# A change to a kernel

A Trainium2 kernel in raw Bass. Each change is traced through the code before it is run; then its result is given, and at the end why.

## The inputs

From the reference program:

~~~python
kernel_name = 'mk_xattn_ffn_d1_seqx_r8_38d9ca'
~~~

The reference program's inputs, by name, type and shape:

~~~text
x: float32 [8, 256, 256]
ctx_2048: float32 [8, 1601, 256]
L0_xattn_W_fc: float32 [256, 256]
L0_xattn_b_fc: float32 [256]
L0_xattn_W_q: float32 [256, 256]
L0_xattn_b_q: float32 [256]
L0_xattn_W_k: float32 [256, 256]
L0_xattn_b_k: float32 [256]
L0_xattn_W_v: float32 [256, 256, 1, 1]
L0_xattn_b_v: float32 [256]
L0_ffn_gate_w: float32 [256, 8]
L0_ffn_base_gate_up: float32 [256, 1024]
L0_ffn_base_down: float32 [512, 256]
L0_ffn_expert_gate_up: float32 [8, 256, 1024]
L0_ffn_expert_down: float32 [8, 512, 256]
~~~

## The kernel

This version passes the check below. Parts that the changes do not touch are left out, as marked.

~~~python
from contextlib import ExitStack
import concourse.bass as bass
from concourse import mybir
F32 = mybir.dt.float32
F32R = mybir.dt.float32r
I32 = mybir.dt.int32
U32 = mybir.dt.uint32
ALU = mybir.AluOpType
ACT = mybir.ActivationFunctionType
AX = mybir.AxisListType
P = 128
B = 8
NQ = 256
NK = 1601
D = 256
# ... lines 16 to 21 left out
KT = -(-NK // P)
GROUPS = 4
GP = PAIRS // GROUPS
GQ = 2 * GP * QT
PHASES = B * GROUPS
# ... lines 27 to 29 left out
CHUNKS = [(0, 384, 0), (384, 384, 0), (768, 384, 0), (1151, 450, 1)]
CW = max(w for _, w, _ in CHUNKS)
CP = -(-CW // 8) * 8
CT = 4
VALUE_STORES = 2 * len(CHUNKS) + 1
RANGES = [(0, 402), (402, 400), (802, 400), (NK - 400, 400)]
SCORES = len(RANGES) * GQ
BANKS = 3
def key_rows(kt):
    return min(P, NK - kt * P)
def chunk_tiles(c):
    last = KT if c == len(CHUNKS) - 1 else 3 * c + 3
    return [(kt, kt * P - CHUNKS[c][0], key_rows(kt)) for kt in range(3 * c, last)]
# ... lines 43 to 51 stand in the diff
    ["S", "S", "0 xfc"],
    ["S", "S"],
    ["1 xp", "S", "1 xres", "V 2", "V 3", "V 4", "V 5", "tm", "S"],
    ["S", "S"],
# ... lines 56 to 63 stand in the diff
def phase_items():
    items, n = [], AHEAD
    for step in STEP:
        row = []
        for text in step:
            words = text.split()
            g = int(words.pop(0)) if words[0].isdigit() else None
            kind, arg = words[0], int(words[1]) if len(words) > 1 else 0
            if kind == "S":
                kind, arg = ("S1", n) if n < SCORES else ("S2", n - SCORES)
                n += 1
            row.append((g, kind, arg))
        items.append(row)
    assert n == SCORES + AHEAD, n
    return items
ITEMS = phase_items()
NO_BANK = ("chi", "fhi", "xchi", "V", "prev", "accout", "stat", "norm")
def active(b, g, kind):
    p = GROUPS * b + g
    if kind in ("f", "chi", "fhi"):
        return p + 6 < PHASES
    if kind in ("p", "v"):
        return p + 5 < PHASES
    if kind in ("S1", "tm"):
        return p + 1 < PHASES
    if kind == "S2":
        return p + 2 < PHASES
    if kind[0] == "x":
        return b + 1 < B
    if kind in ("stat", "norm"):
        return b > 0
    if kind in ("out", "prev", "accout"):
# ... lines 96 to 104 stand in the diff
       ("f", 2, 0), ("f", 2, 1), ("chi", 3, 0), ("p", 1, 0), ("p", 1, 1), ("v", 1, 0), ("v", 1, 1), ("fhi", 2, 0),
       ("f", 3, 0), ("f", 3, 1), ("chi", 4, 0), ("p", 2, 0), ("p", 2, 1), ("v", 2, 0), ("v", 2, 1), ("fhi", 3, 0)]
PRE += [("f", 4, 0), ("S", 0, 0), ("f", 4, 1), ("chi", 5, 0), ("S", 0, 1), ("p", 3, 0), ("S", 0, 2), ("p", 3, 1),
        ("S", 0, 3), ("v", 3, 0), ("S", 0, 4), ("v", 3, 1), ("fhi", 4, 0), ("S", 0, 5), ("S", 0, 6), ("S", 0, 7)]
PRE += [("f", 5, 0), ("S", 0, 8), ("f", 5, 1), ("S", 0, 9), ("p", 4, 0), ("S", 0, 10), ("p", 4, 1), ("S", 0, 11),
        ("v", 4, 0), ("S", 0, 12), ("v", 4, 1), ("fhi", 5, 0), ("S", 0, 13), ("S", 0, 14), ("S", 0, 15)]
PRE += [("S", 1, n) for n in range(AHEAD - 3)] + [("S", 0, n) for n in range(2 * GQ, SCORES)]
PRE += [("S", 1, AHEAD - 3), ("S", 1, AHEAD - 2), ("tm", 0, 0), ("S", 1, AHEAD - 1)]
FIRST_CHUNKS = 5
# ... lines 114 to 127 left out
for _b in range(B):
    for _g in range(GROUPS):
# ... lines 130 to 150 left out
def attention(nc, t, k, x, ctx_t, x1, rows_at, gate_w, gate_up, down, w_at, slot_x, sums):
# ... lines 152 to 154 left out
    with ExitStack() as ctx:
        def sb(name, shape, dt):
            return ctx.enter_context(nc.sbuf_tensor(name, shape, dt))
        def sem(name):
            return ctx.enter_context(nc.semaphore(name))
# ... lines 160 to 172 left out
        st = [ctx.enter_context(nc.psum_tensor(f"st{i}", [P, 4 * NQ], F32)) for i in range(2)]
# ... lines 174 to 186 left out
        kst_in = [sem(f"kst_in{g}") for g in range(GROUPS)]
        qst_in = [sem(f"qst_in{g}") for g in range(GROUPS)]
        v_in = [sem(f"v_in{g}") for g in range(GROUPS)]
# ... lines 190 to 212 left out
        rows_out = sem("rows_out")
# ... lines 214 to 237 left out
        def after(eng, s, value):
            if known(value):
                eng.wait_ge(s, value)
# ... lines 241 to 244 left out
        def bank_free(eng, u):
            after(eng, side_free[u.bank], u.free())
# ... lines 247 to 294 left out
        def pe_val(pe, u, q, c, i):
            pe.wait_ge(lo_f, q + 1)
            bank_free(pe, u)
            for j, (_, o, rows) in enumerate(chunk_tiles(c)[2 * i:2 * i + 2]):
                n = 0
                for k in range(KC):
                    for a, wt in ((fhi, t.whi), (fhi, t.wlo), (flo, t.whi)):
                        mm = pe.matmul(side[u.bank][0:rows, j * D:(j + 1) * D], a[:, k, o:o + rows], wt[:, 2, k, :],
# ... lines 303 to 325 left out
        def pe_transposed_scores(pe, p, g, s):
            if s == 0:
                pe.wait_ge(row_in, 16 * (p + 1))
            after(pe, exp_done, KT * p + s - 1)
            rows, into = key_rows(s), st[(KT * g + s) % 2]
            for i in range(GP):
                mm = pe.matmul(into[0:rows, i * 2 * NQ:(i + 1) * 2 * NQ],
                               t.kst[0:97, GP * g + i, s * P:s * P + rows],
                               t.qst[0:97, GP * g + i, :], start=True, stop=True)
            mm.then_inc(st_full, 1)
        def pe_values(pe, p, b, g, kt):
            rows = key_rows(kt)
            pe.wait_ge(exp_done, KT * p + kt + 1)
            if kt == 0:
                pe.wait_ge(v_in[g], 32 * (b + 1))
                after(pe, acc_out, p)
            for j in range(4):
                mm = pe.matmul(acc[32 * j:32 * j + 32, 0:NQ], t.v[0:rows, g, kt, VS * j:VS * j + 32],
                               prob[0:rows, kt, j * NQ:(j + 1) * NQ], start=(kt == 0), stop=(kt == KT - 1))
# ... lines 345 to 369 left out
        def act_turned_rows(act, u, b):
            unit_full(act, u)
            after(act, rows_lo, b)
            turned = side[u.bank][:, :].rearrange("p (c n) -> p c n", c=KC)
            act.activation(k.xh[:, :, b * NQ:(b + 1) * NQ], turned, ACT.Copy)
            act.activation(k.xt[:, :, :], turned, ACT.Copy).then_inc(side_free[u.bank], 1)
        def act_turned_last(act, u):
            unit_full(act, u)
            act.activation(k.xh[:, :, N - NQ:N], side[u.bank][:, :].rearrange("p (c n) -> p c n", c=KC), ACT.Copy)\
               .then_inc(last_hi, 1)
        def act_gate_high(act):
            act.wait_ge(gate_in, 16)
            act.activation(k.gwh[:, :, :], k.gw[:, :, :], ACT.Copy).then_inc(gate_hi_done, 1)
        def act_gate(act, u, b):
            unit_full(act, u)
            act.activation(k.lt[:, b * NQ:(b + 1) * NQ], side[u.bank][0:E, 0:NQ], ACT.Copy)\
               .then_inc(side_free[u.bank], 1)
        def act_exp(act, p, g, s):
            rows = key_rows(s)
            act.wait_ge(st_full, KT * p + s + 1)
            after(act, pv_done, KT * (p - 1) + s + 1)
            act.activation(prob[0:rows, s, :], st[(KT * g + s) % 2][0:rows, :], ACT.Exp,
                           scale=float(DH) ** -0.5).then_inc(exp_done, 1)
        def act_turned_x(act, u, b, k):
            unit_full(act, u)
            after(act, xlo_done, b)
            act.activation(xr[:, k, :], side[u.bank][:, 0:NQ], ACT.Copy).then_inc(side_free[u.bank], 1)
        def act_high_x(act, u_turn):
            for u in u_turn:
                unit_out(act, u)
            act.activation(xhi[:, :, :], xr[:, :, :], ACT.Copy).then_inc(xhi_done, 1)
# ... lines 401 to 406 left out
        def act_proj_x(act, u, b):
            unit_full(act, u)
            after(act, q_out, 16 * b)
# ... lines 410 to 413 left out
        def act_chunk_high(act, q, c):
            w = CHUNKS[c][1]
            act.wait_ge(raw_in, 16 * (q + 1))
            act.activation(chi[:, :, 0:w], raw[:, :, 0:w], ACT.Copy).then_inc(hi_c, 1)
        def act_fc(act, u, q, c, m):
            w = CHUNKS[c][1]
            unit_full(act, u)
            after(act, lo_f, q)
            act.activation(fc[:, m, 0:w], side[u.bank][:, 0:w], ACT.Relu, bias=t.bias[:, 0, m:m + 1])\
               .then_inc(side_free[u.bank], 1)
        def act_fc_high(act, u_fc, c):
# ... lines 425 to 427 left out
            act.activation(fhi[:, :, 0:w], fc[:, :, 0:w], ACT.Copy).then_inc(hi_f, 1)
        def act_proj(act, u, q, c, m):
            w = CHUNKS[c][1]
            unit_full(act, u)
            after(act, parts_out, 32 * q)
            act.activation(parts[:, 0, m, 0:w], side[u.bank][:, 0:w], ACT.Identity, bias=t.bias[:, 2, m:m + 1])\
               .then_inc(phi_done, 1)
        def act_val(act, u, b, c, i):
            tiles = chunk_tiles(c)[2 * i:2 * i + 2]
            unit_full(act, u)
            after(act, v_out, 16 * (VALUE_STORES * b + 2 * c))
            same = len(tiles) == 2 and tiles[1][2] == P
            for j, k in [(0, 2)] if same else [(j, 1) for j in range(len(tiles))]:
                rows = tiles[j][2]
                dst = vst[0:rows, 2 * i + j:2 * i + j + k, :].rearrange("p k (h s) -> p k h s", s=VS)
                op = act.activation(dst[:, :, :, 0:DH], side[u.bank][0:rows, j * D:(j + k) * D]
                                    .rearrange("p (k h s) -> p k h s", k=k, s=DH), ACT.Copy)
            op.then_inc(side_free[u.bank], 1)
        def act_max_row(act, u, p):
            unit_full(act, u)
            after(act, row_in, 16 * p)
            act.activation(mrow[:, :], side[u.bank][0:GQ, 0:P], ACT.Copy, scale=-1.0)\
               .then_inc(side_free[u.bank], 1)
        def dve_statistics(dve, b):
            dve.wait_ge(x1_ready, GROUPS * (b + 1))
# ... lines 453 to 472 left out
        def dve_normalise_x(dve, b):
            dve.wait_ge(xin_in, 16 * (b + 1))
            after(dve, rows_out, 16 * (b - 2))
            for q in range(QT):
                mean, rstd = k.mv[:, bass.ds(QT * b + q, 1), 0], k.rstd[:, bass.ds(QT * b + q, 1)]
# ... lines 478 to 485 left out
        def dve_resid_x(dve, u, b):
            unit_full(dve, u)
            after(dve, res_in, b)
# ... lines 489 to 496 left out
        def dve_score(dve, u, p, n):
            r, hq = divmod(n, GQ)
            if n == 0:
                after(dve, mx_done, p - 1)
# ... lines 501 to 507 left out
        def dve_acc_out(dve, p):
            dve.wait_ge(pv_done, KT * (p + 1))
            after(dve, x1_ready, p)
            dve.tensor_copy(accsb[:, :], acc[:, 0:NQ]).then_inc(acc_out, 1)
        def dve_out(dve, u, p, b, g):
# ... lines 513 to 516 left out
            dve.tensor_tensor(att, o[:, :, :, 0:DH], rec[:, :, :].unsqueeze(3).broadcast_to([P, QT, 4, DH]),
# ... lines 518 to 537 left out
        def pool_residual(pool, b, u_resid):
            after(pool, x1_out, 16 * b)
            after(pool, rows_done, QT * b)
            unit_out(pool, u_resid)
            for q in range(QT):
                op = pool.tensor_tensor(res[:, q, :], resx[:, q, :], t.bv[:, :], ALU.add)
            op.then_inc(res_in, 1)
# ... lines 545 to 550 left out
        def pool_rows_rstd(pool, b):
            pool.wait_ge(ln_done, 5 * (b + 1))
            q = slice(QT * b, QT * (b + 1))
            pool.tensor_tensor(k.rstd[:, q], t.vare[:, q], t.half[:, q], ALU.pow).then_inc(ln_rstd, 1)
        def pool_load_rows(pool, b):
            pool.wait_ge(rows_out, 16 * (b + 1))
# ... lines 557 to 566 left out
        def pool_empty_slots(pool, p):
# ... lines 568 to 570 left out
            pool.dma_start(slot_x.rearrange("(t p) r -> p t r", p=P)[:, SLOT_PART * p:SLOT_PART * (p + 1), :],
                           t.empty[:, :].unsqueeze(1).broadcast_to([P, SLOT_PART, ROW])).then_inc(empty_out, 16)
        def sp_load_piece(sp, p):
            e, i = weight_piece(p)
            after(sp, piece_out, 32 * p)
# ... lines 576 to 580 left out
        def sp_store_piece(sp, p):
            e, i = weight_piece(p)
            sp.wait_ge(piece_lo_done, p + 1)
            sp.dma_start(w_at[e, 0, i], piece_hi[:, :].bitcast(F32)).then_inc(piece_out, 16)
            sp.dma_start(w_at[e, 1, i], piece[:, :]).then_inc(piece_out, 16)
        def sp_store_rows(sp, b):
            sp.wait_ge(rows_done, QT * (b + 1))
            sp.dma_start(rows_at[:, QT * b:QT * (b + 1), :], xn[:, :, :]).then_inc(rows_out, 16)
        def sp_lent_free(sp):
            b, g = divmod(LENT_FROM - 1, GROUPS)
            unit_full(sp, body_unit(b, b, g, "S1", SCORES - 1))
            sp.wait_ge(exp_done, KT * (LENT_FROM - 1) + 8)
            sp.wait_ge(mx_done, LENT_FROM + 1)
# ... lines 594 to 596 left out
        def sp_load_shared(sp, a):
            load_part(sp, k.wb, w_at, E, a, shared_in)
# ... lines 599 to 601 left out
        def sp_load_chunk(sp, q, b, c):
            o, w, _ = CHUNKS[c]
# ... lines 604 to 615 left out
        def sp_store_values(sp, u_val, b, c):
# ... lines 617 to 620 left out
            for i, (kt, _, rows) in enumerate(tiles[2:]):
                sp.dma_start(v_at[b][0:rows, kt, :], vst[0:rows, 2 + i, :]).then_inc(v_out, 16)
# ... lines 623 to 643 left out
        def sp_load_values(sp, b, g):
# ... lines 645 to 647 left out
            rows = key_rows(KT - 1)
            sp.dma_start(t.v[0:rows, g, KT - 1, 0:GV], v_at[b][0:rows, KT - 1, cols]).then_inc(v_in[g], 16)
# ... lines 650 to 654 left out
        def sp_store(sp, b):
            sp.wait_ge(x1_ready, GROUPS * (b + 1))
            sp.dma_start(x1[b].rearrange("(t p) d -> p t d", p=P), res[:, :, :]).then_inc(x1_out, 16)
        def behind(b, g, n):
            return (b + (g + n) // GROUPS, (g + n) % GROUPS)
        def before(b, g):
            return (b, g - 1) if g else (b - 1, GROUPS - 1)
# ... lines 662 to 664 left out
        def resid_unit(b, at):
            if at == 0:
                return before_unit(("xres", 0, 0))
            return body_unit(b - 1, at - 1, 1, "xres", 0) if isinstance(b, int) else                 Unit(BODY_AT[1, 1, "xres", 0] - UNITS, b - 1)
        def last_scores(units):
            return list({u.bank: u for u in units}.values())
        def pre_scores(p):
            return last_scores([before_unit(u) for u in PRE if u[0] == "S" and u[1] == p])
        def body_scores(b, at, g):
            return last_scores([body_unit(b, at, g, "S1", n) for n in range(AHEAD, SCORES)])
        def rows_of_phase(p):
            return [(s, EXTRA[p, s][1]) for s in range(KT) if EXTRA.get((p, s), ("", 0))[0] == "rows"]
        def rows_unit(b):
            p = [p for (p, s), item in EXTRA.items() if item == ("rows", b)][0]
            at, g = divmod(p, GROUPS)
            return body_unit(at, at, g, "rows", b)
        with nc.Block() as block:
            @block.sync
            def _(sp):
# ... lines 684 to 717 left out
                def body(b, at):
                    for g in range(GROUPS):
                        p, last = GROUPS * b + g, GROUPS * at + g
# ... lines 721 to 727 left out
                        if p == LENT_FROM:
# ... lines 729 to 732 left out
                        if active(at, g, "p"):
# ... lines 734 to 740 left out
                        if active(at, g, "v"):
# ... lines 742 to 753 left out
                        if p == LENT_FROM + 2:
                            sp.wait_ge(piece_out, 32 * WEIGHT_PIECES)
                        if LENT_FROM + 2 <= p <= LENT_FROM + 3:
                            sp_load_shared(sp, p - LENT_FROM - 2)
# ... lines 758 to 762 left out
                sp.wait_ge(rows_out, 16 * B)
# ... lines 764 to 766 left out
            def _(pool):
                pool.memset(t.ident[:, :], 0.0).then_inc(set_done, 1)
                pool.memset(t.half[:, :], -0.5).then_inc(set_done, 1)
# ... lines 770 to 776 left out
                pool.iota(t.empty[:, D + 1:D + 2].bitcast(U32), [[1, 1]], base=N, channel_multiplier=1)\
# ... lines 778 to 780 left out
                pool.tensor_tensor(k.rstd[:, 0:QT], t.vare[:, 0:QT], t.half[:, 0:QT], ALU.pow).then_inc(first_rstd, 1)
                pool_low_x(pool, 0)
                for q in range(FIRST_CHUNKS + 1):
                    if q < FIRST_CHUNKS:
                        pool_chunk_low(pool, q + 1, (q + 1) % len(CHUNKS))
                    pool_fc_low(pool, q, q % len(CHUNKS))
                    if q == 1:
                        pool.wait_ge(rest_var, 1)
                        pool.tensor_tensor(k.rstd[:, QT:], t.vare[:, QT:], t.half[:, QT:], ALU.pow)\
                            .then_inc(rest_rstd, 1)
                def body(b, at):
                    for g in range(GROUPS):
                        p = GROUPS * b + g
# ... lines 794 to 802 stand in the diff
                            pool_fc_low(pool, p + 6, c)
                        if 0 <= p - WEIGHTS_FROM < WEIGHT_PIECES:
                            pool_piece(pool, p - WEIGHTS_FROM)
                        if 0 <= p - EMPTY_FROM < SLOT_PARTS:
                            pool_empty_slots(pool, p - EMPTY_FROM)
                        if p == 0:
                            pool_residual(pool, b, resid_unit(b, at))
                        if p == LENT_FROM:
                            pool.wait_ge(gate_in, 16)
                            pool.wait_ge(piece_out, 32 * WEIGHT_PIECES)
                            pool_load_rows(pool, 0)
                        if p == LENT_FROM + 1:
                            pool_gate_low(pool)
                        for _, done in rows_of_phase(p):
# ... lines 817 to 822 left out
            def _(act):
# ... lines 824 to 828 left out
                for kind, q, arg in PRE:
# ... lines 830 to 832 left out
                    elif kind == "xchi":
# ... lines 834 to 838 left out
                    elif kind == "chi":
                        act_chunk_high(act, q, c)
                        if q == 0:
                            for i in range(3):
                                act.wait_ge(w_in[i], 16)
                                act.activation(t.whi[:, i, :, :], t.wraw[:, i, :, :], ACT.Copy).then_inc(w_hi_done, 1)
# ... lines 845 to 856 left out
                def body(b, at):
                    for g in range(GROUPS):
                        p = GROUPS * b + g
                        for s in range(KT):
                            act_exp(act, p, g, s)
                            for kind, arg in items_of(at, g, s):
                                if kind == "xchi":
# ... lines 864 to 883 left out
                                elif kind == "rows":
                                    act_turned_rows(act, body_unit(b, at, g, kind, arg), arg)
                            if (p, s) == (LENT_FROM + 1, 0):
# ... lines 887 to 893 left out
            def _(dve):
# ... lines 895 to 916 left out
                for kind, q, arg in PRE:
# ... lines 918 to 923 left out
                    elif kind == "S":
# ... lines 925 to 928 left out
                def body(b, at):
                    for g in range(GROUPS):
                        p = GROUPS * b + g
                        if g == 0 and at + 1 < B:
                            dve_normalise_x(dve, b + 1)
                        for s in range(KT):
                            for kind, arg in items_of(at, g, s):
# ... lines 936 to 945 left out
                                elif kind == "accout":
# ... lines 947 to 951 left out
                                elif kind == "norm":
# ... lines 953 to 956 left out
                dve_out(dve, Unit(AT_END), PHASES - 1, B - 1, GROUPS - 1)
# ... lines 958 to 961 left out
            def _(pe):
                for kind, q, arg in PRE:
# ... lines 964 to 983 left out
                    elif kind == "S":
# ... lines 985 to 995 left out
                def body(b, at):
                    for g in range(GROUPS):
                        p = GROUPS * b + g
                        for s in range(KT):
                            pe_transposed_scores(pe, p, g, s)
                            for kind, arg in items_of(at, g, s):
                                if kind == "V":
                                    pe_values(pe, p, b, g, arg)
                                elif kind == "prev":
# ... lines 1005 to 1028 left out
                                elif kind == "rows":
                                    pe_turn_rows(pe, body_unit(b, at, g, kind, arg), arg)
                batches(pe, body)
                for kt in range(8, KT):
                    pe_values(pe, PHASES - 1, B - 1, GROUPS - 1, kt)
                pe_out(pe, Unit(AT_END), PHASES - 1)
                for b in range(B - 1):
                    pe_gate(pe, Unit(AT_END + 1 + b), b)
                pe_turn_last(pe, Unit(AT_END + B))
                pe_gate(pe, Unit(AT_END + B + 1), B - 1, Unit(AT_END + B))
I = 512
E = 8
TOP = 2
FT = I // P
N = B * NQ
T = N // P
# ... lines 1045 to 1052 stand in the diff
LENT = 2 * KC * N + W2 + N
PIECE = 1024
PIECES = WE // PIECE
EARLY = 3
ALL_IN = 16
SLOT_TILES = (TOP * N + E * (P - 1)) // P
XG = 5
YG = 3
ROW = D + 2
WEIGHT_PIECES = (E + 1) * PIECES
# ... lines 1063 to 1065 left out
SLOT_PARTS = SLOT_TILES // SLOT_PART
# ... lines 1067 to 1076 left out
def load_part(eng, dst, w_at, e, a, s):
    eng.dma_start(dst[:, a * WE:(a + 1) * WE].rearrange("p (i n) -> p i n", n=PIECE).bitcast(F32),
                  w_at[e, a].rearrange("i p n -> p i n")).then_inc(s, 16)
def ffn(nc, ident, both, x1, rows_at, w_at, slot_x, acc, out):
    with ExitStack() as ctx:
        def sb(name, shape, dt=F32):
            return ctx.enter_context(nc.sbuf_tensor(name, shape, dt))
        def sem(name):
            return ctx.enter_context(nc.semaphore(name))
        def bank(name):
            return ctx.enter_context(nc.psum_tensor(name, [P, 512], F32))
        xh, xl, wb, lt = both.xh, both.xl, both.wb, both.lt
        with ExitStack() as lent:
            def lend(name, shape, dt=F32):
                return lent.enter_context(nc.sbuf_tensor(name, shape, dt))
            lend("shared", [P, LENT])
            y = lend("y", [P, T, D])
            rows = lend("rows", [P, T, ROW])
# ... lines 1095 to 1103 left out
        ends = ranking[0:1, 0:2, :].rearrange("p i n -> p (i n)")[:, 0:SLOT_TILES * E].rearrange("p (n e) -> p n e", e=E)
        below, ones = [ranking[:, 2 + i, 0:P] for i in range(2)]
        wall = sb("wall", [P, E * W2], F32R)
        xgs = sb("xgs", [P, 4, KC * P], F32R)
        xgh, xgl = [[xgs[:, i + j, :].rearrange("p (k q) -> p k q", k=KC) for j in range(2)] for i in (0, 2)]
        hgh = sb("hgh", [P, FT, P], F32R)
        hgl = sb("hgl", [P, FT, P], F32R)
        xg = sb("xg", [P, XG, ROW])
        sg = sb("sg", [P, I])
# ... lines 1113 to 1119 stand in the diff
        count = sb("count", [P, E])
        iota16 = sb("iota16", [P, T])
        tiles = [sb(f"tiles{i}", [P, E]) for i in range(2)]
        iota_s = sb("iota_s", [1, SLOT_TILES])
        expert_f = sb("expert_f", [1, SLOT_TILES])
        expert = sb("expert", [1, SLOT_TILES], I32)
        need_f = sb("need_f", [1, SLOT_TILES])
        need = sb("need", [1, SLOT_TILES], I32)
        slot_f = sb("slot_f", [P, T, TOP])
        slots = sb("slots", [P, T, TOP], U32)
        weight = sb("weight", [P, T, TOP])
        goal = sb("goal", [P, T], U32)
        pg = [bank(f"pg{i}") for i in range(2)]
        pu = [bank(f"pu{i}") for i in range(2)]
        py = [bank(f"py{i}") for i in range(4)]
        y_in = [sem(f"y_in{c}") for c in range(TC)]
        rows_in = sem("rows_in")
        early_in = sem("early_in")
        late_in = sem("late_in")
        consts = sem("consts")
        out_done = sem("out_done")
        lt_turned = sem("lt_turned")
        chain = sem("chain")
        sub_done = sem("sub_done")
        gate_exp = sem("gate_exp")
        sel_done = sem("sel_done")
        count_full = sem("count_full")
        expert_done = sem("expert_done")
        routed = sem("routed")
        rows_ready = sem("rows_ready")
        rows_out = sem("rows_out")
        g_full = sem("g_full")
        sil_done = sem("sil_done")
        mul_done = sem("mul_done")
        hh_done = sem("hh_done")
        hl_done = sem("hl_done")
        y_full = sem("y_full")
        up_copied = sem("up_copied")
        y_copied = sem("y_copied")
        y_done = sem("y_done")
        y_out = sem("y_out")
        xg_in = [sem(f"xg_in{i}") for i in range(XG)]
        xg_turned = sem("xg_turned")
# ... lines 1163 to 1174 left out
        def after(eng, s, value):
            if value > 0:
                eng.wait_ge(s, value)
        def place(e):
            return wall[:, (E - 1 - e) * W2:(E - e) * W2]
        def shared_product(eng, c, f):
# ... lines 1181 to 1183 left out
            if c < POOL_TC:
                up = up_copy[f % 2]
                eng.wait_ge(up_copied, n + 1)
            after(eng, hl_done, n - 1)
            eng.tensor_tensor(hf[f % 2][:, :], sil[f % 2][:, :], up[:, :], ALU.mult).then_inc(mul_done, 1)
        def shared_low(eng, c, f):
            n = FT * c + f
            eng.wait_ge(hh_done, n + 1)
            eng.tensor_tensor(hl[:, f, :], hf[f % 2][:, :], hh[:, f, :].bitcast(F32), ALU.subtract).then_inc(hl_done, 1)
        def shared_sum(eng, c):
            eng.wait_ge(y_in[c], 16)
            for q in range(TQ):
# ... lines 1196 to 1203 stand in the diff
            return a.rearrange("(t p) d -> p t d", p=P)
        with nc.Block() as block:
            @block.sync
            def _(sp):
                by_tile = x1.rearrange("b (t p) d -> p (b t) d", p=P)
                for c in range(TC):
                    sp.dma_start(y[:, c * TQ:(c + 1) * TQ, :], by_tile[:, c * TQ:(c + 1) * TQ, :]).then_inc(y_in[c], 16)
                    if c == 0:
                        sp.dma_start(rows[:, :, 0:D], rows_at[:, :, :]).then_inc(rows_in, 16)
                for e in range(EARLY):
                    for a in range(2):
                        load_part(sp, place(e), w_at, e, a, early_in)
                def store_y(c):
                    sp.wait_ge(y_done, TQ * (c + 1))
                    sp.dma_start(by_chunk(acc[c * TW:(c + 1) * TW, :]), y[:, c * TQ:(c + 1) * TQ, :])\
                      .then_inc(y_out, 16)
                def load_rows(n):
                    after(sp, yg_out, 16 * (n - XG + 1))
                    sp.dma_start(xg[:, n % XG, :], slot_x[n * P:(n + 1) * P, :]).then_inc(xg_in[n % XG], 16)
                for c in range(TC - 1):
                    store_y(c)
                sp.wait_ge(rows_out, 16 * TOP * T)
# ... lines 1226 to 1237 stand in the diff
                    sp.dma_start(out.rearrange("b q d -> (b q) d")[c * TW:(c + 1) * TW, :],
                                 acc[c * TW:(c + 1) * TW, :]).then_inc(out_done, 16)
                sp.wait_ge(out_done, 16 * TC)
            @block.gpsimd
            def _(pool):
                pool.memset(ones, 1.0).then_inc(consts, 1)
                pool.wait_ge(consts, 1)
                pool.affine_select(out=below, in_=ones, compare_op=ALU.is_gt, fill=0.0,
                                   base=0, pattern=[[1, P]], channel_multiplier=-1).then_inc(consts, 1)
                pool.iota(iota16[:, :], [[P, T]], base=0, channel_multiplier=0,
                          allow_small_or_imprecise_dtypes=True).then_inc(consts, 1)
                pool.iota(iota_s[:, :], [[1, SLOT_TILES]], base=0, channel_multiplier=0,
                          allow_small_or_imprecise_dtypes=True).then_inc(consts, 1)
                pool.iota(goal[:, :], [[P, T]], base=0, channel_multiplier=1).then_inc(consts, 1)
# ... lines 1252 to 1273 stand in the diff
                    after(pool, yg_out, 16 * n)
                    pool.indirect_dma_start(
                        out=acc,
                        out_offset=bass.IndirectOffsetOnAxis(ap=xg[:, n % XG, D + 1:D + 2].bitcast(U32), axis=0),
                        in_=yg[:, n % YG, :], in_offset=None, compute_op=ALU.add).then_inc(yg_out, 16)
            @block.vector
            def _(dve):
                links = [0]
                def link(op):
# ... lines 1283 to 1286 left out
                logits = py[2][:, 0:T * E].rearrange("p (t e) -> p t e", e=E)
                def by_token(a):
                    return a[:, :].unsqueeze(2).broadcast_to([P, T, E])
# ... lines 1290 to 1304 left out
                dve.tensor_scalar(sel[:, :, :], rank[:, :, :], TOP + 0.5, None, ALU.is_lt).then_inc(sel_done, 1)
# ... lines 1306 to 1311 left out
                total = py[3][:, T * E:2 * T * E].rearrange("p (t e) -> p t e", e=E)
                within = py[3][:, 0:T * E].rearrange("p (t e) -> p t e", e=E)
# ... lines 1314 to 1322 left out
                link(dve.tensor_tensor(pick[:, :, :], count[:, :].unsqueeze(1).broadcast_to([P, T, E]),
                                       iota16[:, :].unsqueeze(2).broadcast_to([P, T, E]), ALU.is_gt))
# ... lines 1325 to 1332 left out
                link(dve.tensor_tensor(ends[:, :, :], iota_s[:, :].unsqueeze(2).broadcast_to([1, SLOT_TILES, E]),
                                       ended[0:1, :].unsqueeze(1).broadcast_to([1, SLOT_TILES, E]), ALU.is_ge))
                link(dve.tensor_reduce(expert_f[:, :], ends[:, :, :], AX.X, ALU.add))
                link(dve.tensor_scalar(need_f[:, :], expert_f[:, :], EARLY - 0.5, 32.0 * (E - EARLY), ALU.is_ge,
                                       ALU.mult))
                dve.tensor_scalar(need[:, :], need_f[:, :], 1.0, None, ALU.add).then_inc(late_in, 1)
# ... lines 1339 to 1341 left out
                link(dve.tensor_tensor(slot[:, :, :], slot[:, :, :], total, ALU.subtract))
                link(dve.scalar_tensor_tensor(slot[:, :, 1:E], in0=ended[:, 0:E - 1].unsqueeze(1)
                                              .broadcast_to([P, T, E - 1]), scalar=float(P),
                                              in1=slot[:, :, 1:E], op0=ALU.mult, op1=ALU.add))
                for k in range(TOP):
                    for src, dst in ((slot, slot_f), (comb, weight)):
                        link(dve.scalar_tensor_tensor(pick[:, :, :], in0=rank[:, :, :], scalar=float(k + 1),
                                                      in1=src[:, :, :], op0=ALU.is_equal, op1=ALU.mult))
                        link(dve.tensor_reduce(dst[:, :, k], pick[:, :, :], AX.X, ALU.add))
# ... lines 1351 to 1357 stand in the diff
                        if f == 1:
                            shared_sum(dve, c - 1)
                        if f > 0:
                            shared_low(dve, c, f - 1)
                    shared_low(dve, c, FT - 1)
                shared_sum(dve, TC - 1)
                def low_x(n):
                    dve.wait_ge(xgh_done, n + 1)
                    dve.tensor_tensor(xgl[n % 2][:, :, :], py[0][:, 0:D].rearrange("p (k q) -> p k q", k=KC),
# ... lines 1367 to 1371 left out
                def product(n):
                    dve.wait_ge(sg_done, n + 1)
                    dve.wait_ge(up_full, n + 1)
                    after(dve, hg_turned, n)
                    dve.tensor_tensor(hg[:, :], sg[:, :], pu[0][:, :], ALU.mult).then_inc(hg_done, 1)
                def scaled(n):
                    dve.wait_ge(yg_full, n + 1)
                    after(dve, yg_out, 16 * (n - YG + 1))
                    dve.tensor_scalar(yg[:, n % YG, :], py[1][:, 0:D], xg[:, n % XG, D:D + 1], None, ALU.mult)\
                       .then_inc(yg_done, 1)
                low_x(0)
                for n in range(SLOT_TILES):
                    if n > 0:
                        low_h(n - 1)
                    if n + 1 < SLOT_TILES:
# ... lines 1387 to 1390 left out
                low_h(SLOT_TILES - 1)
                scaled(SLOT_TILES - 1)
            @block.scalar
            def _(act):
                def shared_high(c, f):
                    n = FT * c + f
                    act.wait_ge(mul_done, n + 1)
                    after(act, y_full, TQ * c)
                    act.activation(hh[:, f, :], hf[f % 2][:, :], ACT.Copy).then_inc(hh_done, 1)
                def copy_y(c):
# ... lines 1401 to 1408 stand in the diff
                    for f in range(FT):
                        n = FT * c + f
                        act.wait_ge(g_full, n + 1)
                        after(act, mul_done, n - 1)
# ... lines 1413 to 1419 stand in the diff
                    shared_high(c, FT - 1)
                def turn_x(n):
                    act.wait_ge(xg_turned, n + 1)
                    after(act, up_full, n - 1)
                    act.activation(xgh[n % 2][:, :, :], py[0][:, 0:D].rearrange("p (k q) -> p k q", k=KC), ACT.Copy)\
                       .then_inc(xgh_done, 1)
                def turn_h(n):
                    act.wait_ge(hg_turned, n + 1)
                    after(act, yg_full, n)
                    act.activation(hgh[:, :, :], pu[1][:, :].rearrange("p (f q) -> p f q", f=FT), ACT.Copy)\
                       .then_inc(hgh_done, 1)
                turn_x(0)
                for n in range(SLOT_TILES):
                    act.wait_ge(gate_full, n + 1)
                    after(act, hg_done, n)
                    act.activation(sg[:, :], pg[n % 2][:, :], ACT.Silu).then_inc(sg_done, 1)
                    if n > 0:
# ... lines 1437 to 1442 stand in the diff
                def gate_up(c, f):
                    n = FT * c + f
                    after(pe, mul_done, n - 1)
                    for dst, o in ((pg[f % 2], f * P), (pu[f % 2], I + f * P)):
                        i = 0
                        for a, part in ((xh, 0), (xh, WE), (xl, 0)):
                            for ck in range(KC):
                                at = part + ck * 2 * I + o
                                mm = pe.matmul(dst[:, :], wb[:, at:at + P], a[:, ck, c * TW:(c + 1) * TW],
                                               start=(i == 0), stop=(i == 3 * KC - 1))
                                i += 1
                    mm.then_inc(g_full, 1)
                def counts():
                    pe.wait_ge(sel_done, 1)
                    pe.wait_ge(consts, 3)
                    sel_all = sel[:, :, :].rearrange("p t e -> p (t e)")
                    pe.matmul(py[3][:, 0:T * E], below, sel_all, start=True, stop=True)
                    pe.matmul(py[3][:, T * E:2 * T * E], ones, sel_all, start=True, stop=True)\
                      .then_inc(count_full, 1)
                def down(c):
# ... lines 1463 to 1469 stand in the diff
                                at = part + WD + f * D
                                mm = pe.matmul(py[q % 2][:, 0:D], a[:, f, q * P:(q + 1) * P], wb[:, at:at + D],
                                               start=(i == 0), stop=(i == 3 * FT - 1))
                                i += 1
                        mm.then_inc(y_full, 1)
                for i in range(T):
                    mm = pe.transpose(py[2][:, i * E:(i + 1) * E], lt[:, i * P:(i + 1) * P], ident[0:E, 0:E])
                mm.then_inc(lt_turned, 1)
# ... lines 1478 to 1484 stand in the diff
                down(TC - 1)
                def turn_x(n):
                    pe.wait_ge(xg_in[n % XG], 16 * (n // XG + 1))
                    after(pe, xgl_done, n)
                    for ck in range(KC):
                        mm = pe.transpose(py[0][:, ck * P:(ck + 1) * P], xg[:, n % XG, ck * P:(ck + 1) * P], ident[:, :])
                    mm.then_inc(xg_turned, 1)
                def turn_h(n):
                    pe.wait_ge(hg_done, n + 1)
                    after(pe, hgl_done, n)
                    for f in range(FT):
                        mm = pe.transpose(pu[1][:, f * P:(f + 1) * P], hg[:, f * P:(f + 1) * P], ident[:, :])
# ... lines 1497 to 1499 left out
                def needed(n):
                    return pe.value_load(need[0:1, n:n + 1], min_val=1, max_val=1 + 32 * (E - EARLY))
                def up_half(n, w, dst, o, full, load):
                    i, loaded = 0, None
                    for a, part in ((xgh, 0), (xgh, WE), (xgl, 0)):
                        for ck in range(KC):
                            mm = pe.matmul(dst[:, :], a[n % 2][:, ck, :],
                                           wall[:, bass.ds(w * W2 + part + ck * 2 * I + o, I)],
# ... lines 1508 to 1513 left out
                def down_half(n, w):
                    pe.wait_ge(hgl_done, n + 1)
                    after(pe, yg_done, n)
                    i = 0
                    for a, part in ((hgh, 0), (hgh, WE), (hgl, 0)):
                        for f in range(FT):
                            mm = pe.matmul(py[1][:, 0:D], a[:, f, :],
                                           wall[:, bass.ds(w * W2 + part + WD + f * D, D)],
# ... lines 1522 to 1526 left out
                pe.wait_ge(early_in, 32 * EARLY)
                pe.wait_ge(y_done, T)
                turn_x(0)
                w_last = w_now
                for n in range(SLOT_TILES):
                    pe.wait_ge(xgl_done, n + 1)
                    after(pe, sg_done, n - 1)
                    if n < ALL_IN:
                        pe.wait_ge(late_in, need_now)
                    elif n == ALL_IN:
                        pe.wait_ge(late_in, 1 + 32 * (E - EARLY))
# ... lines 1538 to 1540 left out
                    after(pe, hg_done, n)
                    w_next = up_half(n, w_now, pu[0], I, up_full, weights if n + 1 < SLOT_TILES else None)
                    if n + 1 < SLOT_TILES:
# ... lines 1544 to 1547 left out
                turn_h(SLOT_TILES - 1)
                down_half(SLOT_TILES - 1, w_last)
class Kept:
    pass
def attend(nc, t, k, x, ctx_t, w_fc, b_fc, w_q, b_q, w_k, b_k, w_v, b_v, x1, rows_at, gate_w, gate_up, down, w_at,
           slot_x, acc):
    with ExitStack() as ctx:
        def sb(name, shape, dt):
            return ctx.enter_context(nc.sbuf_tensor(name, shape, dt))
        t.kst = sb("kst", [P, PAIRS, NK], F32R)
        t.qst = sb("qst", [P, PAIRS, 2 * NQ], F32R)
        t.v = sb("v", [P, GROUPS, KT, VW], F32)
# ... lines 1560 to 1566 left out
        t.half = sb("half", [P, B * QT], F32)
# ... lines 1568 to 1577 left out
        attention(nc, t, k, x, ctx_t, x1, rows_at, gate_w, gate_up, down, w_at, slot_x, acc)
def program(nc, x, ctx_t, w_fc, b_fc, w_q, b_q, w_k, b_k, w_v, b_v, gate_w, gate_up, down, out):
    x1 = nc.dram_tensor("x1", [B, NQ, D], F32).ap()
    w_at = nc.dram_tensor("w_at", [E + 1, 2, PIECES, P, PIECE], F32).ap()
    slot_x = nc.dram_tensor("slot_x", [SLOT_TILES * P, ROW], F32).ap()
# ... lines 1583 to 1585 left out
    with ExitStack() as ctx:
        def sb(name, shape, dt=F32):
            return ctx.enter_context(nc.sbuf_tensor(name, shape, dt))
# ... lines 1589 to 1594 left out
        with ExitStack() as place:
            def first(name, shape, dt=F32):
                return place.enter_context(nc.sbuf_tensor(name, shape, dt))
# ... lines 1598 to 1617 left out
        with ExitStack() as place:
            def then(name, shape, dt=F32):
                return place.enter_context(nc.sbuf_tensor(name, shape, dt))
# ... lines 1621 to 1627 left out
        with nc.sbuf_tensor("lent", [P, taken], F32):
            attend(nc, t, k, x, ctx_t, w_fc, b_fc, w_q, b_q, w_k, b_k, w_v, b_v, x1, rows_at, gate_w, gate_up, down,
                   w_at, slot_x, acc)
        ffn(nc, k.ident, k, x1, rows_at, w_at, slot_x, acc, out)
def kernel(**inputs):
# ... lines 1633 to 1635 left out
    a = {n: np.asarray(v) for n, v in inputs.items()}
# ... lines 1637 to 1648 left out
    ins = [nc.dram_tensor(n, v.shape, mybir.dt.from_np(v.dtype), kind="ExternalInput").ap()
           for n, v in arrays.items()]
# ... lines 1651 to 1654 left out
~~~

## The check

Each version is built for the chip and then run in the instruction-level simulator with its race detector on. The run must end, and the outputs must be finite and agree with the reference within bounds. A version can fail by a data race, a semaphore race, a deadlock, NaN or inf, wrong values, a read of memory that it has not written, or a refusal by the build. The simulator fills memory that was never written with NaN and refuses most reads of bytes that still belong to an earlier tile.

## Change 1, to the kernel above

~~~diff
--- before.py
+++ after.py
@@ -43,9 +43,9 @@
 STEP = [
     ["p 0", "0 xturn 0", "p 1", "1 stat"],
     ["S", "v 0", "S", "0 xturn 1"],
-    ["S", "1 norm"],
+    ["S"],
     ["S", "S", "v 1", "S", "chi", "S"],
-    ["S", "S", "prev 8", "prev 9", "prev 10", "prev 11", "prev 12", "accout", "S", "0 xchi"],
+    ["S", "S", "1 norm", "prev 8", "prev 9", "prev 10", "prev 11", "prev 12", "accout", "S", "0 xchi"],
     ["S", "S", "f 0", "S", "S"],
     ["S", "f 1", "S", "S"],
     ["fhi", "S", "out", "V 0", "V 1", "S"],
@@ -56,8 +56,8 @@
     ["S", "S", "V 6", "V 7", "S", "S", "S"],
 ]
 LENT_FROM = PHASES - GROUPS - 1
-ROWS_AT = [(LENT_FROM, 6), (LENT_FROM, 9), (LENT_FROM + 1, 5), (LENT_FROM + 1, 8), (LENT_FROM + 2, 5), (LENT_FROM + 2, 8),
-           (LENT_FROM + 3, 5)]
+ROWS_AT = [(LENT_FROM, 10), (LENT_FROM + 1, 4), (LENT_FROM + 1, 10), (LENT_FROM + 2, 4), (LENT_FROM + 2, 10),
+           (LENT_FROM + 3, 4), (LENT_FROM + 3, 10)]
 EXTRA = {at: ("rows", b) for b, at in enumerate(ROWS_AT)}
 ORDER = [x for step in STEP for x in step]
 AHEAD = ORDER[ORDER.index("tm"):].count("S")
@@ -96,9 +96,11 @@
         return p > 0
     return True
 def items_of(b, g, s):
-    extra = EXTRA.get((GROUPS * b + g, s))
-    return [(kind, arg) for at, kind, arg in ITEMS[s] if at in (None, g) and active(b, g, kind)] +\
-        ([extra] if extra else [])
+    items = [(kind, arg) for at, kind, arg in ITEMS[s] if at in (None, g) and active(b, g, kind)]
+    if (GROUPS * b + g, s) in EXTRA:
+        at = [kind in ("V", "prev") for kind, _ in items].index(True)
+        items.insert(at, EXTRA[GROUPS * b + g, s])
+    return items
 PRE = [("chi", 0, 0), ("f", 0, 0), ("f", 0, 1), ("xturn", 0, 0), ("xturn", 0, 1), ("xchi", 0, 0), ("chi", 1, 0),
        ("fhi", 0, 0), ("xfc", 0, 0), ("f", 1, 0), ("f", 1, 1), ("chi", 2, 0), ("xp", 0, 0),
        ("p", 0, 0), ("p", 0, 1), ("v", 0, 0), ("v", 0, 1), ("fhi", 1, 0), ("xres", 0, 0),
@@ -794,9 +796,10 @@
                         c = behind(b, g, 6)[1]
                         if g == 1 and at > 0:
                             pool_rows_rstd(pool, b - 1)
-                            pool_residual(pool, b, resid_unit(b, at))
                         if active(at, g, "chi"):
                             pool_chunk_low(pool, p + 6, c)
+                        if g == 1 and at > 0:
+                            pool_residual(pool, b, resid_unit(b, at))
                         if g == 0 and at + 1 < B:
                             pool_low_x(pool, b + 1)
                         if active(at, g, "fhi"):
@@ -1045,8 +1048,7 @@
 TW = 512
 TC = N // TW
 TQ = TW // P
-POOL_TC = 2
-SUM_TC = 1
+POOL_TC = 1
 WD = KC * 2 * I
 WE = WD + FT * D
 W2 = 2 * WE
@@ -1113,7 +1115,8 @@
         hg = sb("hg", [P, I])
         yg = sb("yg", [P, YG, D])
         slot, pick = [yg[:, 2, i * T * E:(i + 1) * T * E].rearrange("p (t e) -> p t e", e=E) for i in range(2)]
-        up_copy, y_copy = [sg, hg], [yg[:, i, :] for i in range(2)]
+        up_copy = [sg, hg]
+        y_copy = [yg[:, 0, :], yg[:, 1, :], sg[:, 0:D], sg[:, D:2 * D]]
         beats = xg[:, :, :].rearrange("p i r -> p (i r)")[:, 0:T * E * E].rearrange("p (t a b) -> p t a b", a=E, b=E)
         top = sb("top", [P, T])
         sel = sb("sel", [P, T, E])
@@ -1196,8 +1199,8 @@
                 i = TQ * c + q
                 eng.wait_ge(y_full, i + 1)
                 part_y = py[q % 2][:, 0:D]
-                if c < SUM_TC:
-                    part_y = y_copy[q % 2]
+                if c < POOL_TC:
+                    part_y = y_copy[q]
                     eng.wait_ge(y_copied, i + 1)
                 eng.tensor_tensor(y[:, i, :], part_y, y[:, i, :], ALU.add).then_inc(y_done, 1)
         def by_chunk(a):
@@ -1226,12 +1229,7 @@
                 for n in range(XG):
                     load_rows(n)
                 store_y(TC - 1)
-                sp.wait_ge(y_out, 16 * TC)
-                for e in range(EARLY, E):
-                    for a in range(2):
-                        load_part(sp, place(e), w_at, e, a, late_in)
-                    load_rows(XG + e - EARLY)
-                for n in range(XG + E - EARLY, SLOT_TILES):
+                for n in range(XG, SLOT_TILES):
                     load_rows(n)
                 sp.wait_ge(yg_out, 16 * SLOT_TILES)
                 for c in range(TC):
@@ -1252,22 +1250,23 @@
                 for c in range(POOL_TC):
                     for f in range(FT):
                         shared_product(pool, c, f)
-                        if f == 1 and 0 < c <= SUM_TC:
-                            shared_sum(pool, c - 1)
                         if f > 0:
                             shared_low(pool, c, f - 1)
                     shared_low(pool, c, FT - 1)
                 pool.wait_ge(rows_in, 16)
+                pool.tensor_copy(rows[:, :, D + 1:D + 2].bitcast(U32), goal[:, :].unsqueeze(2)).then_inc(rows_ready, 1)
                 pool.wait_ge(routed, 1)
-                pool.tensor_copy(rows[:, :, D + 1:D + 2].bitcast(U32), goal[:, :].unsqueeze(2)).then_inc(rows_ready, 1)
                 for k in range(TOP):
-                    after(pool, rows_out, 16 * T * k)
-                    pool.tensor_copy(rows[:, :, D:D + 1], weight[:, :, k:k + 1]).then_inc(rows_ready, 1)
-                    pool.wait_ge(rows_ready, k + 2)
-                    for i in range(T):
-                        pool.indirect_dma_start(
-                            out=slot_x, out_offset=bass.IndirectOffsetOnAxis(ap=slots[:, i, k:k + 1], axis=0),
-                            in_=rows[:, i, :], in_offset=None).then_inc(rows_out, 16)
+                    for half in range(2):
+                        ready, some = 2 * k + half, range(half * T // 2, (half + 1) * T // 2)
+                        after(pool, rows_out, 8 * T * (ready - 1))
+                        pool.tensor_copy(rows[:, some.start:some.stop, D:D + 1], weight[:, some.start:some.stop, k:k + 1])\
+                            .then_inc(rows_ready, 1)
+                        pool.wait_ge(rows_ready, ready + 2)
+                        for i in some:
+                            pool.indirect_dma_start(
+                                out=slot_x, out_offset=bass.IndirectOffsetOnAxis(ap=slots[:, i, k:k + 1], axis=0),
+                                in_=rows[:, i, :], in_offset=None).then_inc(rows_out, 16)
                 pool.wait_ge(y_out, 16 * TC)
                 for n in range(SLOT_TILES):
                     pool.wait_ge(yg_done, n + 1)
@@ -1351,7 +1350,6 @@
                 dve.tensor_copy(slots[:, :, :], slot_f[:, :, :]).then_inc(routed, 1)
                 dve.wait_ge(mul_done, FT * POOL_TC)
                 dve.wait_ge(hl_done, FT * POOL_TC)
-                dve.wait_ge(y_done, TQ * SUM_TC)
                 for c in range(POOL_TC, TC):
                     for f in range(FT):
                         shared_product(dve, c, f)
@@ -1401,8 +1399,7 @@
                     for q in range(TQ):
                         i = TQ * c + q
                         act.wait_ge(y_full, i + 1)
-                        after(act, y_done, i - 1)
-                        act.activation(y_copy[q % 2], py[q % 2][:, 0:D], ACT.Copy).then_inc(y_copied, 1)
+                        act.activation(y_copy[q], py[q % 2][:, 0:D], ACT.Copy).then_inc(y_copied, 1)
                 act.wait_ge(sub_done, 1)
                 act.activation(ex[:, :, :], ex[:, :, :], ACT.Exp).then_inc(gate_exp, 1)
                 for c in range(TC):
@@ -1413,7 +1410,7 @@
                         act.activation(sil[f % 2][:, :], pg[f % 2][:, :], ACT.Silu).then_inc(sil_done, 1)
                         if c < POOL_TC:
                             act.activation(up_copy[f % 2][:, :], pu[f % 2][:, :], ACT.Copy).then_inc(up_copied, 1)
-                        if f == 1 and 0 < c <= SUM_TC:
+                        if f == 1 and 0 < c <= POOL_TC:
                             copy_y(c - 1)
                         if f > 0:
                             shared_high(c, f - 1)
@@ -1437,6 +1434,12 @@
                         turn_h(n - 1)
                     if n + 1 < SLOT_TILES:
                         turn_x(n + 1)
+                    if n == 0:
+                        act.wait_ge(rows_out, 16 * TOP * T)
+                        act.wait_ge(y_out, 16 * TC)
+                    if n < 2 * (E - EARLY):
+                        e = EARLY + n // 2
+                        load_part(act, place(e), w_at, e, n % 2, late_in)
                 turn_h(SLOT_TILES - 1)
             @block.tensor
             def _(pe):
@@ -1463,7 +1466,7 @@
                     pe.wait_ge(hl_done, FT * (c + 1))
                     for q in range(TQ):
                         n = TQ * c + q
-                        after(pe, y_done, n - 1)
+                        after(pe, y_copied if n - 2 < TQ * POOL_TC else y_done, n - 1)
                         i = 0
                         for a, part in ((hh, 0), (hh, WE), (hl, 0)):
                             for f in range(FT):
@@ -1478,7 +1481,7 @@
                 for c in range(TC):
                     for f in range(FT):
                         gate_up(c, f)
-                        if (c, f) == (1, 0):
+                        if (c, f) == (0, 2):
                             counts()
                         if f == 1 and c > 0:
                             down(c - 1)
~~~

### Trace

1. Hunks in order.
 - STEP: `1 norm` moves from step 2 to step 4, ahead of `prev 8`.
 - ROWS_AT: the seven row turns move to steps 10 and 4 of phases 27 to 30.
 - items_of: the extra item is inserted before the first `V` or `prev`.
 - Pool body: `pool_residual` goes after `pool_chunk_low`.
 - Constants: POOL_TC 2 to 1, SUM_TC removed.
 - y_copy: four buffers, two of them in `sg`.
 - shared_sum: uses `y_copy[q]` for c < 1.
 - SP: late weight loads and `wait_ge(y_out, 16 * TC)` removed.
 - Pool: shared_sum gone; the `goal` copy goes before `routed`; the scatter is split in halves over `rows`, `rows_ready`, `rows_out`.
 - DVE: the wait on `y_done` removed.
 - ACT: copy_y loses its `y_done` wait; late loads on `late_in` are issued in the tile loop.
 - PE: down waits on `y_copied` or `y_done`; counts() moves to (0, 2).

2. Does `index(True)` find something at each row turn? LENT_FROM = 32 - 4 - 1 = 27. Step 4 holds `prev 8` to `prev 12`, active for p > 0. Step 10 holds `V 2` to `V 5`. Every entry uses 4 or 10, so no ValueError. Rows 6 turns at (30, 10), while its norm runs in batch 7, g = 1, phase 29, which is earlier. The bank table of lines 114 to 150 is left out.

3. Can norm and `pool_residual` wait on each other? At g = 1 Pool runs `pool_rows_rstd(b - 1)` first, then chunk_low, whose high part comes from ACT `chi` in step 3, then the residual with `after(pool, rows_done, QT * b)`. DVE norm in step 4 needs the rstd, already issued ahead of both. No cycle shows in the printed lines.

4. Who sums chunk 0 now? DVE starts at c = 1, and at f == 1 calls `shared_sum(dve, c - 1)`, so c - 1 = 0, 1, 2, then TC - 1 = 3. `y_done` comes from DVE alone, 16 in all. For c = 0 it waits `y_copied` i + 1. ACT calls copy_y(0) at c = 1, f = 1, under `0 < c <= POOL_TC`. The counts agree.

5. Are `y_copy[2]` and `[3]`, in `sg`, free? `up_copy[0]` is `sg`, last read by Pool's product (0, 2). ACT at n = 5 has passed `after(act, mul_done, n - 1)`, value 4, so all four Pool products are done. The next writer of `sg` is Silu for tile 0, behind gate_full, and PE first does `pe.wait_ge(y_done, T)`. That follows the DVE reads. `slot` and `pick` lie in yg[:, 2], disjoint from the first two copies.

6. PE down by hand. n = 2 waits y_copied 1, n = 3 waits 2, n = 4 waits 3 (py[0], last filled at n = 2), n = 5 waits 4. n = 6 waits y_done 5, the DVE read of n = 4. n = 15 waits y_done 14. Each bank is released by its real reader.

7. Does the middle of the shared loop deadlock? PE gate_up(1, 1) needs mul_done 4 (Pool). down(0) needs hl_done 4 (Pool and ACT's shared_high(0, 3)). ACT copy_y(0) follows y_full. DVE product(1, 1) needs sil_done, issued before copy_y, then sums and waits `hh_done` 5, which ACT gives after copy_y. counts() at (0, 2) needs sel_done and consts 3; the exp on ACT precedes its chunk loop, and consts are Pool's first instructions. No cycle.

8. Late loads on ACT. Wall regions for e = 3 to 7 cover elements 0 to 5 * 6144 = 30720, over shared (16384), y (4096), rows (4128) and other lent buffers. `act.wait_ge(rows_out, 16 * TOP * T)` = 512 covers `rows`; `act.wait_ge(y_out, 16 * TC)` covers y, and through y_done and y_full the PE reads of wb, xh, hh and hl. `late_in` gets 1 from DVE before any scatter, then 160 from DMAs; the waits are 1 or 161. The 1 is ordered before the DMAs through routed and rows_out.

9. Could PE wait for 161 before ACT has issued all ten loads? Issue ends in ACT iteration 9, which needs gate_full 10, so tiles 0 to 9 must use experts 0 to 2. With 4096 slots over 8 experts the mean is 512, so three experts take about 12 tiles or more. It depends on the drawn routing and is possible only with a strong skew.

10. `goal` copy before `routed`. The iota on Pool wrote `goal`, and the copy reads it on Pool. The Trainium skill, on the GPSIMD engine, warns that consecutive Pool instructions are no barrier between cores. Here Pool has waited `hh_done`, fed by ACT after `mul_done` from a Pool product issued after the iota, and the partitions match per core. `rows` columns 0:D came under rows_in. Closed.

11. Scatter halves. T = 16, so each half has 8 DMAs, 128 increments.
 - ready = 0: `after(pool, rows_out, 8 * T * (ready - 1))` is -128, skipped. Copy into rows[0:8, D], wait rows_ready 2, DMAs i = 0 to 7.
 - ready = 1: value 0, skipped. Copy into rows[8:16, D], wait 3, DMAs i = 8 to 15. Sixteen DMAs may be in flight, 256 increments due.
 - ready = 2: wait rows_out >= 128, then overwrite rows[0:8, D], which DMAs 0 to 7 read.
 - ready = 3: wait 256, with up to 384 due, then overwrite rows[8:16, D].

12. Does 128 mean that the first eight DMAs finished? Each DMA's 16 increments arrive from separate engines. The DMA page of the Trainium skill says two DMAs in flight on one semaphore can fill each other's count, that completion order is not issue order, and that each in-flight slot wants its own semaphore. Increments of DMAs 8 to 15 can make up the 128 while one of 0 to 7 is still reading its row. The old line `after(pool, rows_out, 16 * T * k)` waited 256 with exactly 256 issued, so it was exact. No other line between the halves holds the second group back: `rows_ready` counts only Pool copies.

13. Do other printed waits take a partial count of DMAs in flight? `y_in[c]`, `xg_in[n % XG]` and `v_in[g]` are split per buffer, `yg_out` is serialised by `after(pool, yg_out, 16 * n)`, and `need` asks for all 161 rather than the count of one expert. The halves are the only exception among the lines traced.

14. Ranking. The wait at ready = 2 is certain to be reached, since both groups are issued with nothing between, and different increments can satisfy it. The unordered overwrite of rows[0:8, D] is its consequence, so a data race is the second reading. The routing skew of step 9 is remote and later. The forecast is a semaphore race on `rows_out`.

Verdict before the run: it fails with a semaphore race (chance of passing: 24 in 100).

### Result

The version failed with a semaphore race.

~~~text
SemaphoreRace: Pool (I-14666) waits for semaphore $196 rows_out >= 128, which can be met by Pool (I-14617) (incremented it to 16), Pool (I-14620) (incremented it to 32), Pool (I-14623) (incremented it to 48), Pool (I-14626) (incremented it to 64), Pool (I-14629) (incremented it to 80), Pool (I-14632) (incremented it to 96), Pool (I-14635) (incremented it to 112), Pool (I-14638) (incremented it to 128) and also by Pool (I-14643) (incremented it to 144), Pool (I-14646) (incremented it to 160), Pool (I-14649) (incremented it to 176), Pool (I-14652) (incremented it to 192), Pool (I-14655) (incremented it to 208), Pool (I-14658) (incremented it to 224), Pool (I-14661) (incremented it to 240), Pool (I-14664) (incremented it to 256): on hardware the wait may pass after either.
~~~

## Trying a fix

Step 12 found this fault. The wait for 128 is the one at `ready` = 2; the increments listed to 128 are the first half's, those from 144 to 256 the second's. A semaphore per half makes each count exact and keeps both halves in flight.

~~~diff
--- before.py
+++ after.py
@@ -1151,5 +1151,5 @@
         routed = sem("routed")
         rows_ready = sem("rows_ready")
-        rows_out = sem("rows_out")
+        rows_out = [sem(f"rows_out{i}") for i in range(2)]
         g_full = sem("g_full")
         sil_done = sem("sil_done")
@@ -1226,5 +1226,6 @@
                 for c in range(TC - 1):
                     store_y(c)
-                sp.wait_ge(rows_out, 16 * TOP * T)
+                for half in range(2):
+                    sp.wait_ge(rows_out[half], 8 * TOP * T)
                 for n in range(XG):
                     load_rows(n)
@@ -1260,5 +1261,5 @@
                     for half in range(2):
                         ready, some = 2 * k + half, range(half * T // 2, (half + 1) * T // 2)
-                        after(pool, rows_out, 8 * T * (ready - 1))
+                        after(pool, rows_out[half], 8 * T * k)
                         pool.tensor_copy(rows[:, some.start:some.stop, D:D + 1], weight[:, some.start:some.stop, k:k + 1])\
                             .then_inc(rows_ready, 1)
@@ -1267,5 +1268,5 @@
                             pool.indirect_dma_start(
                                 out=slot_x, out_offset=bass.IndirectOffsetOnAxis(ap=slots[:, i, k:k + 1], axis=0),
-                                in_=rows[:, i, :], in_offset=None).then_inc(rows_out, 16)
+                                in_=rows[:, i, :], in_offset=None).then_inc(rows_out[half], 16)
                 pool.wait_ge(y_out, 16 * TC)
                 for n in range(SLOT_TILES):
@@ -1436,5 +1437,6 @@
                         turn_x(n + 1)
                     if n == 0:
-                        act.wait_ge(rows_out, 16 * TOP * T)
+                        for half in range(2):
+                            act.wait_ge(rows_out[half], 8 * TOP * T)
                         act.wait_ge(y_out, 16 * TC)
                     if n < 2 * (E - EARLY):
~~~

At `k` = 1 each half waits for 128 on its own semaphore, where exactly 128 have been issued; its next eight DMAs follow that wait. SP and ACT wait for 256 on both, the full totals. One more semaphore is taken, and a left-out use of `rows_out` would break, though none is likely. The routing skew of step 9 or a hidden second race remains the main risk. Chance of passing: 85 in 100.

The patched version passed the check.

The run confirms that exact counts per half clear the message, and that no left-out use of `rows_out`, which the forecast could only call unlikely, broke the build. The patched version was not run on a chip. It cures the fault and gives up no overlap between the halves. The wait at `ready` 3, 256 with up to 384 due, had the same slip and is mended too; no run tested that wait alone.

## Why change 1 failed

The rule comes from the message, and the Trainium skill's DMA page supports it: a partial count on a semaphore shared by DMAs in flight does not say which DMA finished. Before the change, `after(pool, rows_out, 16 * T * k)` waited for 256 with exactly 256 issued, which protected these lines.

A chip could be harmed too: the skill reports stale data on trn2 from two in-flight DMAs sharing a semaphore. Here a row could be scattered with the second choice's weight.

The trace in hindsight. The forecast was right, and steps 11 and 12 decided it.

Step 9 rested on a guess about the drawn routing. The patched version keeps those ACT loads and `late_in` waits, so its pass settles that doubt for these inputs only. Step 2 left the bank table and step 3 the unprinted norm lines open; the patched version keeps those edits as well, so the simulator met no fault there.

To carry over. When a batch of DMAs on one semaphore is split so that a later part is issued before the earlier part is waited for, compare each wait value with everything that may be due on that semaphore. An increment that the wait does not count is safe only if it is ordered after the wait or after the increments that the wait counts; otherwise wait for all that is due, or give each part its own semaphore.
